# Mean square of the third normalisation moved from VectorE statistics to ScalarE squares with an accumulator, and GpSimd inverse root behind its own semaphores

A Trainium2 kernel in raw Bass, reviewed for correctness before it was run.

## The reference

~~~python
import numpy as np
import jax
import jax.numpy as jnp
def _softmax(x, axis=-1):
    return jax.nn.softmax(x, axis=axis)
def _gelu(x):
    return jax.nn.gelu(x, approximate=True)
def _silu(x):
    return jax.nn.silu(x)
def _sigmoid(x):
    return jax.nn.sigmoid(x)
def _layernorm(x, axis=-1, eps=1e-05):
    m = jnp.mean(x, axis=axis, keepdims=True)
    v = jnp.var(x, axis=axis, keepdims=True)
    return (x - m) / jnp.sqrt(v + eps)
def _scatter_add(tgt, idx, src, axis=0):
    return tgt.at[idx].add(src)
def _segment_sum(src, seg, n):
    return jax.ops.segment_sum(src, seg, n)
kernel_name = 'mk_cond_seq_d2_seqx_r8_16bda9'
def setup_inputs(seed: int=0):
    np.random.seed(seed)
    _w = jnp.asarray
    def _rec_inputs():
        import jax
        import jax.numpy as jnp
        _rk = jax.random.key(seed)
        x = 7.22e-05 + 1 * jax.random.normal(jax.random.fold_in(_rk, 1), (4, 256, 256), jnp.float32)
        _lenS = 256 - jax.random.randint(jax.random.fold_in(_rk, 7), (4,), 0, max(1, 256 // 4) + 1, jnp.int32)
        _lenS2 = 256 - jax.random.randint(jax.random.fold_in(_rk, 8), (4,), 0, max(1, 256 // 4) + 1, jnp.int32)
        cond_2048 = 0.0061147 + 1.02565 * jax.random.normal(jax.random.fold_in(_rk, 11), (4, 256), jnp.float32)
        pos_BxS = jnp.broadcast_to(jnp.arange(256, dtype=jnp.int32), (4, 256))
        _validS = jnp.arange(256)[None, :] < _lenS[:, None]
        _validS2 = jnp.arange(256)[None, :] < _lenS2[:, None]
        _causal = jnp.tril(jnp.ones((256, 256), dtype=bool))
        mask_1x1xSxS_ff0 = jnp.where(jnp.ones((1, 1, 256, 256), dtype=bool), 0.0, -1000000000.0).astype(jnp.float32)
        mask_Bx1xSxS_bf1 = jnp.ones((4, 1, 256, 256), dtype=bool)
        return (x, cond_2048, pos_BxS, mask_1x1xSxS_ff0, mask_Bx1xSxS_bf1)
    x, cond_2048, pos_BxS, mask_1x1xSxS_ff0, mask_Bx1xSxS_bf1 = _rec_inputs()
    def _L0_cond_setup():
        import jax, jax.numpy as jnp
        import numpy as np
        B, L, C, H = (2, 256, 256, 16)
        COND = 256
        HID = 4 * C
        LN_EPS = 1e-06
        def _ln(x):
            m = jnp.mean(x, axis=-1, keepdims=True)
            v = jnp.mean((x - m) ** 2, axis=-1, keepdims=True)
            return (x - m) / jnp.sqrt(v + LN_EPS)
        def _gelu_tanh(u):
            c = np.sqrt(2.0 / np.pi).astype(np.float32)
            return 0.5 * u * (1.0 + jnp.tanh(c * (u + 0.044715 * u ** 3)))
        key = jax.random.key(seed)
        ks = jax.random.split(key, 8)
        s = 0.02
        return {'x': jax.random.normal(ks[0], (B, L, C), jnp.float32), 'cond_BD': jax.random.normal(ks[1], (B, COND), jnp.float32), 'attn_bias': jnp.zeros((1, 1, L, L), jnp.float32), 'Wqkv': jax.random.normal(ks[2], (3 * C, C), jnp.float32) * s, 'q_bias': jnp.zeros((C,), jnp.float32), 'v_bias': jnp.zeros((C,), jnp.float32), 'scale_mul_log': jnp.full((1, H, 1, 1), np.log(4.0), jnp.float32), 'Wproj': jax.random.normal(ks[3], (C, C), jnp.float32) * s, 'bproj': jnp.zeros((C,), jnp.float32), 'Wada': jax.random.normal(ks[4], (6 * C, COND), jnp.float32) * s, 'bada': jnp.zeros((6 * C,), jnp.float32), 'Wfc1': jax.random.normal(ks[5], (HID, C), jnp.float32) * s, 'bfc1': jnp.zeros((HID,), jnp.float32), 'Wfc2': jax.random.normal(ks[6], (C, HID), jnp.float32) * s, 'bfc2': jnp.zeros((C,), jnp.float32)}
    _L0_cond_all = _L0_cond_setup()
    _L0_cond_in = {k: v for k, v in _L0_cond_all.items() if k in ('Wqkv', 'q_bias', 'v_bias', 'scale_mul_log', 'Wproj', 'bproj', 'Wada', 'bada', 'Wfc1', 'bfc1', 'Wfc2', 'bfc2')}
    del _L0_cond_all
    def _L1_cond_setup():
        import jax, jax.numpy as jnp
        import numpy as np
        D_MODEL = 256
        D_HEAD = 64
        N_HEADS = D_MODEL // D_HEAD
        EPS_NORM = 1e-06
        EPS_COS = 1e-06
        ROPE_BASE = 10000.0
        NEG_INF = -1e+30
        def _rms_norm(x, scale, eps):
            mean_sq = jnp.mean(jnp.square(x), axis=-1, keepdims=True)
            return x * (scale * jax.lax.rsqrt(mean_sq + eps))
        def _scale_for_cosine_sim(q, k, scale, eps):
            sqrt_scale = jnp.sqrt(scale)
            sq = jnp.sum(jnp.square(q), axis=-1, keepdims=True)
            sk = jnp.sum(jnp.square(k), axis=-1, keepdims=True)
            return (q * (sqrt_scale * jax.lax.rsqrt(sq + eps)), k * (sqrt_scale * jax.lax.rsqrt(sk + eps)))
        def _rope(q, k):
            l, e = (q.shape[-2], q.shape[-1])
            half = e // 2
            inv_freq = 1.0 / ROPE_BASE ** (jnp.arange(0, half, dtype=jnp.float32) / half)
            theta = jnp.arange(l, dtype=jnp.float32)[:, None] * inv_freq[None, :]
            cos, sin = (jnp.cos(theta), jnp.sin(theta))
            def rot(t):
                t1, t2 = (t[..., :half], t[..., half:])
                return jnp.concatenate([t1 * cos - t2 * sin, t1 * sin + t2 * cos], axis=-1)
            return (rot(q), rot(k))
        key = jax.random.key(seed)
        ks = jax.random.split(key, 6)
        n, l = (4, 128)
        x = jax.random.normal(ks[0], (n, l, D_MODEL), dtype=jnp.float32)
        pos = jnp.broadcast_to(jnp.arange(l, dtype=jnp.int32)[None, :], (n, l))
        mask = jnp.ones((n, 1, l, l), dtype=bool)
        cond = jax.random.normal(ks[1], (n, D_MODEL), dtype=jnp.float32)
        norm_w = jax.random.normal(ks[2], (D_MODEL, D_MODEL), dtype=jnp.float32) * 0.02
        qkv_w = jax.random.normal(ks[3], (3 * D_MODEL, D_MODEL), dtype=jnp.float32) * 0.02
        scale = jnp.full((N_HEADS,), 10.0, dtype=jnp.float32)
        out_w = jax.random.normal(ks[4], (D_MODEL, D_MODEL), dtype=jnp.float32) * 0.02
        return {'x': x, 'pos': pos, 'mask': mask, 'cond': cond, 'norm_w': norm_w, 'qkv_w': qkv_w, 'scale': scale, 'out_w': out_w}
    _L1_cond_all = _L1_cond_setup()
    _L1_cond_in = {k: v for k, v in _L1_cond_all.items() if k in ('norm_w', 'qkv_w', 'scale', 'out_w')}
    del _L1_cond_all
    return {'x': x, 'cond_2048': cond_2048, 'pos_BxS': pos_BxS, 'mask_1x1xSxS_ff0': mask_1x1xSxS_ff0, 'mask_Bx1xSxS_bf1': mask_Bx1xSxS_bf1, 'L0_cond_Wqkv': _L0_cond_in['Wqkv'], 'L0_cond_q_bias': _L0_cond_in['q_bias'], 'L0_cond_v_bias': _L0_cond_in['v_bias'], 'L0_cond_scale_mul_log': _L0_cond_in['scale_mul_log'], 'L0_cond_Wproj': _L0_cond_in['Wproj'], 'L0_cond_bproj': _L0_cond_in['bproj'], 'L0_cond_Wada': _L0_cond_in['Wada'], 'L0_cond_bada': _L0_cond_in['bada'], 'L0_cond_Wfc1': _L0_cond_in['Wfc1'], 'L0_cond_bfc1': _L0_cond_in['bfc1'], 'L0_cond_Wfc2': _L0_cond_in['Wfc2'], 'L0_cond_bfc2': _L0_cond_in['bfc2'], 'L1_cond_norm_w': _L1_cond_in['norm_w'], 'L1_cond_qkv_w': _L1_cond_in['qkv_w'], 'L1_cond_scale': _L1_cond_in['scale'], 'L1_cond_out_w': _L1_cond_in['out_w']}
def reference(x, cond_2048, pos_BxS, mask_1x1xSxS_ff0, mask_Bx1xSxS_bf1, L0_cond_Wqkv, L0_cond_q_bias, L0_cond_v_bias, L0_cond_scale_mul_log, L0_cond_Wproj, L0_cond_bproj, L0_cond_Wada, L0_cond_bada, L0_cond_Wfc1, L0_cond_bfc1, L0_cond_Wfc2, L0_cond_bfc2, L1_cond_norm_w, L1_cond_qkv_w, L1_cond_scale, L1_cond_out_w):
    import jax
    import jax.numpy as jnp
    def _L0_cond_ref(x, cond_BD, attn_bias, Wqkv, q_bias, v_bias, scale_mul_log, Wproj, bproj, Wada, bada, Wfc1, bfc1, Wfc2, bfc2):
        import jax, jax.numpy as jnp
        import numpy as np
        B, L, C, H = (2, 256, 256, 16)
        COND = 256
        HID = 4 * C
        LN_EPS = 1e-06
        def _ln(x):
            m = jnp.mean(x, axis=-1, keepdims=True)
            v = jnp.mean((x - m) ** 2, axis=-1, keepdims=True)
            return (x - m) / jnp.sqrt(v + LN_EPS)
        def _gelu_tanh(u):
            c = np.sqrt(2.0 / np.pi).astype(np.float32)
            return 0.5 * u * (1.0 + jnp.tanh(c * (u + 0.044715 * u ** 3)))
        Bs, Lx, Cx = x.shape
        D = Cx // H
        ada = (jax.nn.silu(cond_BD) @ Wada.T + bada).reshape(Bs, 1, 6, Cx)
        gamma1, gamma2, scale1, scale2, shift1, shift2 = [ada[:, :, i, :] for i in range(6)]
        def attn(xin):
            qkv_bias = jnp.concatenate([q_bias, jnp.zeros_like(q_bias), v_bias])
            qkv = (xin @ Wqkv.T + qkv_bias).reshape(Bs, Lx, 3, H, D)
            qkv = jnp.transpose(qkv, (2, 0, 3, 1, 4))
            q, k, v = (qkv[0], qkv[1], qkv[2])
            sm = jnp.exp(jnp.minimum(scale_mul_log, jnp.log(jnp.float32(100.0))))
            qn = q / jnp.maximum(jnp.linalg.norm(q, axis=-1, keepdims=True), 1e-12) * sm
            kn = k / jnp.maximum(jnp.linalg.norm(k, axis=-1, keepdims=True), 1e-12)
            scores = jnp.einsum('bhqd,bhkd->bhqk', qn, kn) + attn_bias
            p = jax.nn.softmax(scores, axis=-1)
            o = jnp.einsum('bhqk,bhkd->bhqd', p, v)
            o = jnp.transpose(o, (0, 2, 1, 3)).reshape(Bs, Lx, Cx)
            return o @ Wproj.T + bproj
        x = x + attn(_ln(x) * (scale1 + 1.0) + shift1) * gamma1
        h = _gelu_tanh((_ln(x) * (scale2 + 1.0) + shift2) @ Wfc1.T + bfc1)
        x = x + (h @ Wfc2.T + bfc2) * gamma2
        return x
    def _L1_cond_ref(x, pos, mask, cond, norm_w, qkv_w, scale, out_w):
        import jax, jax.numpy as jnp
        import numpy as np
        D_MODEL = 256
        D_HEAD = 64
        N_HEADS = D_MODEL // D_HEAD
        EPS_NORM = 1e-06
        EPS_COS = 1e-06
        ROPE_BASE = 10000.0
        NEG_INF = -1e+30
        def _rms_norm(x, scale, eps):
            mean_sq = jnp.mean(jnp.square(x), axis=-1, keepdims=True)
            return x * (scale * jax.lax.rsqrt(mean_sq + eps))
        def _scale_for_cosine_sim(q, k, scale, eps):
            sqrt_scale = jnp.sqrt(scale)
            sq = jnp.sum(jnp.square(q), axis=-1, keepdims=True)
            sk = jnp.sum(jnp.square(k), axis=-1, keepdims=True)
            return (q * (sqrt_scale * jax.lax.rsqrt(sq + eps)), k * (sqrt_scale * jax.lax.rsqrt(sk + eps)))
        def _rope(q, k):
            l, e = (q.shape[-2], q.shape[-1])
            half = e // 2
            inv_freq = 1.0 / ROPE_BASE ** (jnp.arange(0, half, dtype=jnp.float32) / half)
            theta = jnp.arange(l, dtype=jnp.float32)[:, None] * inv_freq[None, :]
            cos, sin = (jnp.cos(theta), jnp.sin(theta))
            def rot(t):
                t1, t2 = (t[..., :half], t[..., half:])
                return jnp.concatenate([t1 * cos - t2 * sin, t1 * sin + t2 * cos], axis=-1)
            return (rot(q), rot(k))
        n, l, d = x.shape
        skip = x
        ada = cond @ norm_w.T + 1.0
        h = _rms_norm(x, ada[:, None, :], EPS_NORM)
        qkv = h @ qkv_w.T
        qkv = qkv.reshape(n, l, 3, N_HEADS, D_HEAD)
        qkv = jnp.transpose(qkv, (2, 0, 3, 1, 4))
        q, k, v = (qkv[0], qkv[1], qkv[2])
        q, k = _scale_for_cosine_sim(q, k, scale[:, None, None], EPS_COS)
        q, k = _rope(q, k)
        scores = jnp.einsum('bhle,bhme->bhlm', q, k)
        scores = jnp.where(mask, scores, NEG_INF)
        attn = jax.nn.softmax(scores, axis=-1)
        o = jnp.einsum('bhlm,bhme->bhle', attn, v)
        o = jnp.transpose(o, (0, 2, 1, 3)).reshape(n, l, d)
        return o @ out_w.T + skip
    x = _L0_cond_ref(x, cond_2048, mask_1x1xSxS_ff0, L0_cond_Wqkv, L0_cond_q_bias, L0_cond_v_bias, L0_cond_scale_mul_log, L0_cond_Wproj, L0_cond_bproj, L0_cond_Wada, L0_cond_bada, L0_cond_Wfc1, L0_cond_bfc1, L0_cond_Wfc2, L0_cond_bfc2)
    x = _L1_cond_ref(x, pos_BxS, mask_Bx1xSxS_bf1, cond_2048, L1_cond_norm_w, L1_cond_qkv_w, L1_cond_scale, L1_cond_out_w)
    return x
_drawn_inputs = setup_inputs
def setup_inputs(seed=0):
    import zlib
    import numpy as np
    out = dict(_drawn_inputs(seed))
    spreads = {'L0_cond_q_bias': (0.0, 0.8),
     'L0_cond_v_bias': (0.0, 0.8),
     'L0_cond_scale_mul_log': (1.3862943649291992, 0.6),
     'L0_cond_bproj': (0.0, 0.373),
     'L0_cond_bada': (0.0, 0.409),
     'L0_cond_bfc1': (0.0, 0.8),
     'L0_cond_bfc2': (0.0, 0.355),
     'L1_cond_scale': (10.0, 0.6)}
    factors = {'L0_cond_Wqkv': 8.0,
     'L0_cond_Wproj': 5.885,
     'L1_cond_norm_w': 6.821,
     'L1_cond_qkv_w': 3.693,
     'L1_cond_out_w': 3.65}
    for name, (base, spread) in spreads.items():
        noise = np.random.default_rng([zlib.crc32(name.encode()), seed]).standard_normal(out[name].shape)
        drawn = base * np.exp(spread * noise) if base else spread * noise
        out[name] = jnp.asarray(drawn.astype(out[name].dtype))
    for name, factor in factors.items():
        out[name] = (out[name] * factor).astype(out[name].dtype)
    return out
~~~

## The kernel before

This version passed the check below.

Parts that the change does not touch are left out, as marked.

~~~python
from contextlib import ExitStack
import numpy as np
import concourse.bass as bass
from concourse import mybir
F32 = mybir.dt.float32
F32R = mybir.dt.float32r
BF16 = mybir.dt.bfloat16
I32 = mybir.dt.int32
ALU = mybir.AluOpType
ACT = mybir.ActivationFunctionType
AX = mybir.AxisListType
P = 128
B, L, C = 4, 256, 256
NT = B * L // P
TB = L // P
FC = C // P
H0, D0 = 16, C // 16
PAIRS = H0 // 2
SLOT = 64
H1, D1 = 4, C // 4
HID = 4 * C
HC = HID // P
LN_EPS = 1e-6
LOG100 = float(np.log(np.float32(100.0)))
NEG = -1e30
RING = 3
R_QK, R_V, R_PF, R_SML, R_SC = 0, 512, 768, 1280, 1296
R_END = 1300
R_KZERO = C
FILL = 2
ORDER = [(name, *map(int, filter(None, rest.split(".")))) for name, _, rest in (word.partition(":") for word in """
# ... lines 32 to 69 left out
FIRST_SCORE = min(i for i, step in enumerate(ORDER) if step[0] == "max0")
# ... lines 71 to 117 left out
class Ring:
    def __init__(self, order):
        self.number, self.emptied = {}, {}
        counts = {"dve": 0, "act": 0}
        for step in order:
            for key, engine in units_of(step):
                assert key not in self.number, key
                self.number[key] = len(self.number)
                counts[engine] += 1
                self.emptied[key] = (engine, counts[engine])
        self.keys = list(self.number)
def positions(order, kinds):
    out = {}
    for step in order:
        if step[0] in kinds:
            out[(kinds.index(step[0]), step[1])] = len(out)
    return out
def build(nc, x, wqkv, wproj, wada, wfc1, wfc2, wnorm, wqkv1, wout1, cols, rows, rope, bias, mask, out):
    ring_plan = Ring(ORDER)
    stat_no = positions(ORDER, ["stats0", "stats1", "stats2"])
    norm_keys = [key[1:] for key in ring_plan.keys if key[0] == "xT"]
    norm_no = {key: n for n, key in enumerate(norm_keys)}
    with ExitStack() as ctx:
        def sb(name, shape, dt=F32):
            return ctx.enter_context(nc.sbuf_tensor(name, shape, dt))
        def sem(name):
            return ctx.enter_context(nc.semaphore(name))
        xs = sb("xs", [P, NT, C])
        x2 = sb("x2", [P, NT, C])
        wqkv_hi, wqkv_lo = (sb(n, [P, FC, 3 * C], F32R) for n in ("wqkv_hi", "wqkv_lo"))
        wp_hi, wp_lo = (sb(n, [P, FC, C], F32R) for n in ("wp_hi", "wp_lo"))
        wo_hi, wo_lo = (sb(n, [P, FC, C], F32R) for n in ("wo_hi", "wo_lo"))
        stage_a = sb("stage_a", [P, FC * 6 * C])
        stage_b = sb("stage_b", [P, 2048])
        gam = sb("gam", [P, B, 2 * C])
        stack = sb("stack", [P, TB, 2 * H0, SLOT], F32R)
        qstk = sb("qstk", [P, 2, PAIRS, L], F32R)
        kstk = sb("kstk", [P, 2, PAIRS, L], F32R)
# ... lines 156 to 179 left out
        sqs = sb("sqs", [P, 2 * H1])
        half_neg = sb("half_neg", [P, TB])
        half_pos = sb("half_pos", [P, H1])
        bnst = sb("bnst", [P, 3, B, TB, 6])
        mv = sb("mv", [P, 3, B, TB, 2])
        ve = sb("ve", [P, 3, B, TB])
        rstd = sb("rstd", [P, 3, B, TB])
        zero_col = sb("zero_col", [P, 1])
        ss = sb("ss", [P, TB, 2 * H0])
        rn = sb("rn", [P, TB, 2 * H0])
        nt = sb("nt", [P, TB, 2 * H0])
        nm = sb("nm", [P, TB, 2, PAIRS])
        shp = sb("shp", [P, TB, 2, 2, PAIRS])
        rv = sb("rv", [P, 4, 4])
        nm1 = sb("nm1", [P, 2, H1])
        sums1 = sb("sums1", [P, 2, H1])
        inv1 = sb("inv1", [P, 2, H1])
        cnt = sb("cnt", [P, 1])
        flag = sb("flag", [1, 1], I32)
        term = stage_a[:, 2048:2048 + C]
        at = stage_a[:, 2304:2304 + FC * L].rearrange("p (f n) -> p f n", f=FC)
        shs = stage_a[0:4 * PAIRS, 2816:2816 + L]
        wnorm_sb = gam[:, 0, :].rearrange("p (f n) -> p f n", f=FC)
        mask_u8 = o_tok[:, :, :].rearrange("p t n -> p (t n)").bitcast(mybir.dt.uint8)\
            .rearrange("p (b t k) -> p b t k", b=B, t=TB)
        sel_f = o_raw[:, 1, :].rearrange("p (h n) -> p h n", h=H1)
        gam_rows = o_raw[0:2 * B, 0, :]
        wgam_sb = stage_a[:, 0:1024].rearrange("p (f n) -> p f n", f=FC)
        wada_sb = stage_a[:, 1024:3072].rearrange("p (k f s n) -> p k f s n", k=2, f=FC, s=2)
        gam_bias = x2[0:2 * B, 0:2, :].rearrange("p t n -> p (t n)")
        rope_a = stage_a[:, 0:1024].rearrange("p (t n) -> p t n", t=2)
        rope_b = stage_a[:, 1024:2048].rearrange("p (t n) -> p t n", t=2)
        stack_flat = stack[:, :, :, :].rearrange("p t h s -> p t (h s)")
        h_hi = (qstk[:, 0], stack_flat[:, 0].rearrange("p (c n) -> p c n", c=HC))
        h_lo = (qstk[:, 1], stack_flat[:, 1].rearrange("p (c n) -> p c n", c=HC))
        w1_hi, w1_lo = (w1_sb[:, k, :].rearrange("p (f n) -> p f n", f=FC) for k in range(2))
        w2_hi, w2_lo = kstk[:, 0], kstk[:, 1]
# ... lines 217 to 224 left out
        psx = ctx.enter_context(nc.psum_tensor("psx", [P, 2, 2, TB, L], F32))
        ring = ctx.enter_context(nc.psum_tensor("ring", [P, RING, 512], F32))
        pv = ctx.enter_context(nc.psum_tensor("pv", [P, 512], F32))
        s_col, s_row, s_bias, s_mask, s_rope, s_norm, s_wada, s_wada2, s_wq, s_wp, s_w1, s_w2, s_wq1, s_wo = (
            sem(f"in_{n}") for n in ("col", "row", "bias", "mask", "rope", "norm", "wada", "wada_rest", "wq", "wp",
                                     "w1", "w2", "wq1", "wo"))
        s_x = [sem(f"in_x{b}") for b in range(B)]
        s_gam = sem("in_gamma_bias")
        kbias_zero = sem("k_bias_zero")
        mask_ready = sem("mask_ready")
        const_ready = sem("const_ready")
        ring_full = sem("ring_full")
        ring_dve, ring_act = sem("ring_emptied_by_vector"), sem("ring_emptied_by_scalar")
        silu_exp, silu_ready, silu2_ready = sem("silu_exp"), sem("silu_ready"), sem("silu_twice_ready")
        rows_hi, rows_ready = sem("gamma_rows_added"), sem("gamma_rows_ready")
        sml_min = sem("scale_mul_log_clamped")
        mod_ready = sem("mod_ready")
        scales_ready = sem("scales_ready")
        flag_ready = sem("flag_ready")
        w_hi, w_lo_d, w_lo_p = sem("weights_hi"), sem("weights_lo_vector"), sem("weights_lo_pool")
        xb_ready = sem("x_bias_ready")
        x2_ready, x2b_ready, x3_ready = sem("x2_ready"), sem("x2_bias_ready"), sem("x3_ready")
        stats_ready, rstd_ready = sem("stats_ready"), sem("rstd_ready")
        xh_ready, xmt_ready, xm_ready = sem("xh_ready"), sem("xmt_ready"), sem("xm_ready")
        sq_ready, seed_ready, rn_ready = sem("sq_ready"), sem("seed_ready"), sem("rn_ready")
        qn_ready, stk_hi, stk_lo = sem("qn_ready"), sem("stack_hi"), sem("stack_lo")
        stk_hi_first = sem("stack_hi_first")
        nm_ready, shp_ready, shift_in = sem("negmax_ready"), sem("shift_ready"), sem("shift_in")
        s_full, exp_done = sem("scores_full"), sem("exp_done")
        pv_full, pv_taken = sem("pv_full"), sem("pv_taken")
        at_ready = sem("heads_ready")
        sq1_ready, seed1_ready, rn1_ready = sem("sq1_ready"), sem("seed1_ready"), sem("rn1_ready")
        cos_done, rope_done = sem("cos_done"), sem("rope_done")
        max1_ready, diag_ready, heads1_hi = sem("max1_ready"), sem("diag_ready"), sem("heads1_hi")
        h_hi_ready, h_lo_ready = sem("h_hi_ready"), sem("h_lo_ready")
        s_out = sem("out_stored")
        dve_step, pool_step = sem("vector_step"), sem("pool_step")
        block = ctx.enter_context(nc.Block())
        def full(key):
            return ring_full, ring_plan.number[key] + 1
        def emptied(key):
            engine, value = ring_plan.emptied[key]
            return (ring_dve if engine == "dve" else ring_act), value
        def bank(key):
            return ring[:, ring_plan.number[key] % RING, :]
        def previous_in_bank(key):
            n = ring_plan.number[key] - RING
            return ring_plan.keys[n] if n >= 0 else None
        def stepper(eng, s):
            count = [0]
            def step(ins):
                count[0] += 1
                ins.then_inc(s, 1)
                eng.wait_ge(s, count[0])
            return step
# ... lines 280 to 283 left out
        def _(sp):
            def load_x(b):
                sp.dma_start(xs[:, TB * b:TB * b + TB, :].rearrange("p t n -> p (t n)"), x[b]).then_inc(s_x[b], 16)
            sp.dma_start(col[:, :], cols).then_inc(s_col, 16)
            load_x(0)
# ... lines 289 to 328 left out
        def _(pool):
            g = nc.gpsimd
            step = stepper(pool, pool_step)
            g.memset(half_neg[:, :], -0.5)
            g.memset(half_pos[:, :], 0.5)
            g.memset(zero_col[:, :], 0.0)
# ... lines 335 to 340 left out
            def rstd_of(kind, b):
                pool.wait_ge(stats_ready, stat_no[(kind, b)] + 1)
                g.tensor_tensor(rstd[:, kind, b, :], ve[:, kind, b, :], half_neg[:, 0:TB], ALU.pow)\
                 .then_inc(rstd_ready, 1)
            def inverse_root(seeded, b, n):
                pool.wait_ge(seeded, b + 1)
                y, x_, t = rn[:, :, 0:n], ss[:, :, 0:n], nt[:, :, 0:n]
                for _ in range(3):
                    step(g.tensor_tensor(t, x_, y, ALU.mult))
                    step(g.tensor_tensor(t, t, y, ALU.mult))
                    step(g.tensor_scalar(t, t, -0.5, 1.5, ALU.mult, ALU.add))
                    step(g.tensor_tensor(y, y, t, ALU.mult))
            for step_ in ORDER:
                name, b = step_[0], step_[1] if len(step_) > 1 else None
                i_ = step_[2] if len(step_) > 2 else None
                if name == "const_stack":
                    step(g.memset(stack[:, :, :, 48:64].bitcast(F32), 0.0))
                    g.memset(stack[:, :, H0:2 * H0, 48:50].bitcast(F32), 1.0).then_inc(const_ready, 1)
                if name == "const_v":
                    step(g.memset(vs[:, :, :, :, 16:32], 0.0))
                    g.memset(vs[:, :, :, :, 16:17], 1.0).then_inc(const_ready, 1)
                if name == "const_sel":
                    step(g.memset(sel_f, 0.0))
                    for j in range(2):
                        step(g.affine_select(out=sel_f, in_=sel_f, compare_op=ALU.not_equal,
                                             fill=1.0, base=-H1 * j, pattern=[[-1, H1], [0, P]],
                                             channel_multiplier=1))
                    g.tensor_copy(sel[:, :, :], sel_f).then_inc(const_ready, 1)
                if name == "mask":
                    pool.wait_ge(s_mask, 16)
                    g.tensor_scalar(mask_add[:, :, :, :], mask_u8, -1.0, -NEG, ALU.add, ALU.mult)\
                     .then_inc(mask_ready, 1)
                if name in ("stats0", "stats1", "stats2"):
                    rstd_of(int(name[-1]), b)
                if name == "square0":
                    t = TB * b + i_
                    pool.wait_ge(*emptied(("qk", t)))
                    if t >= TB:
                        pool.wait_ge(stk_hi, t - TB + 1)
                        pool.wait_ge(stk_lo, t - TB + 1)
                    g.tensor_tensor(qn[:, t % TB, :], qk[:, t % TB, :], qk[:, t % TB, :], ALU.mult)\
                     .then_inc(sq_ready, 1)
                if name == "root0":
                    inverse_root(seed_ready, b, 2 * H0)
                    if b == 0:
                        pool.wait_ge(scales_ready, 1)
                    g.tensor_tensor(rn[:, :, 0:H0], rn[:, :, 0:H0], sm[:, :].unsqueeze(1).to_broadcast([P, TB, H0]),
                                    ALU.mult).then_inc(rn_ready, 1)
                if name == "xbias0":
                    tiles = slice(TB * b, TB * b + TB)
                    pool.wait_ge(*emptied(("gam", b)))
                    pool.wait_ge(xh_ready, norm_no[(0, b)] + 1)
                    if b >= 1:
                        pool.wait_ge(x2b_ready, b)
                    step(g.tensor_tensor(term, gam[:, b, 0:C], row[:, R_PF:R_PF + C], ALU.mult))
                    g.tensor_tensor(xs[:, tiles, :], xs[:, tiles, :], term.unsqueeze(1).to_broadcast([P, TB, C]),
                                    ALU.add).then_inc(xb_ready, 1)
                if name == "xbias1":
                    tiles = slice(TB * b, TB * b + TB)
                    pool.wait_ge(xb_ready, b + 1)
                    step(g.tensor_tensor(term, gam[:, b, C:2 * C], row[:, R_PF + C:R_PF + 2 * C], ALU.mult))
                    pool.wait_ge(x2_ready, b + 1)
                    g.tensor_tensor(xs[:, tiles, :], x2[:, tiles, :], term.unsqueeze(1).to_broadcast([P, TB, C]),
                                    ALU.add).then_inc(x2b_ready, 1)
                if name == "split_w1":
                    pool.wait_ge(w_hi, 4)
                    g.tensor_tensor(w1_lo, stage_a[:, 0:FC * HID].rearrange("p (f n) -> p f n", f=FC),
                                    w1_hi, ALU.subtract).then_inc(w_lo_p, 1)
                if name == "split_w2":
                    pool.wait_ge(w_hi, 5)
                    g.tensor_tensor(w2_lo, stage_b[:, :].rearrange("p (f n) -> p f n", f=HC),
                                    w2_hi, ALU.subtract).then_inc(w_lo_p, 1)
                if name == "split_wqkv1":
                    pool.wait_ge(w_hi, 6)
                    g.tensor_tensor(wqkv_lo[:, :, :], stage_a[:, 0:FC * 3 * C].rearrange("p (f n) -> p f n", f=FC),
                                    wqkv_hi[:, :, :], ALU.subtract).then_inc(w_lo_p, 1)
                if name == "split_wout1":
                    pool.wait_ge(w_hi, 7)
                    g.tensor_tensor(wo_lo[:, :, :], stage_b[:, 0:FC * C].rearrange("p (f n) -> p f n", f=FC),
                                    wo_hi[:, :, :], ALU.subtract).then_inc(w_lo_p, 1)
                if name == "square1":
                    t = TB * b + i_
                    if t >= TB:
                        pool.wait_ge(*full(("T1", t - TB)))
                    pool.wait_ge(*emptied(("qk1", t)))
                    g.tensor_tensor(qn[:, t % TB, :], qk[:, t % TB, :], qk[:, t % TB, :], ALU.mult)\
                     .then_inc(sq1_ready, 1)
                if name == "root1":
                    inverse_root(seed1_ready, b, 2 * H1)
                    g.tensor_tensor(rn[:, :, 0:2 * H1], rn[:, :, 0:2 * H1],
                                    sqs[:, :].unsqueeze(1).to_broadcast([P, TB, 2 * H1]), ALU.mult).then_inc(rn1_ready, 1)
                if name == "cos":
                    t = TB * b + i_
                    if t == 0:
                        pool.wait_ge(s_rope, 16)
                        pool.wait_ge(w_hi, 6)
                        pool.wait_ge(w_lo_p, 3)
                    pool.wait_ge(*emptied(("qk1", t)))
                    if t >= TB:
                        pool.wait_ge(rope_done, t - TB + 1)
                    g.tensor_tensor(rope_a[:, t % 2, :].rearrange("p (g d) -> p g d", d=D1 // 2),
                                    qk[:, t % TB, :].rearrange("p (g d) -> p g d", d=D1 // 2),
                                    rope_sb[:, t % TB, 0:1, :].to_broadcast([P, 4 * H1, D1 // 2]),
                                    ALU.mult).then_inc(cos_done, 1)
                if name == "key_scales":
                    pool.wait_ge(s_row, 32)
                    g.tensor_tensor(sqs[:, 0:H1], row[:, R_SC:R_SC + H1], half_pos[:, 0:H1], ALU.pow)
                    step(g.tensor_tensor(sqs[:, H1:2 * H1], row[:, R_SC:R_SC + H1], half_pos[:, 0:H1], ALU.pow))
        @block.scalar
        def _(act):
# ... lines 451 to 454 left out
            def modulate(kind, b):
# ... lines 456 to 465 left out
                for f in range(FC):
                    if kind == 2:
                        ins = a.activation(xmt[:, f, :], src[:, f, :], ACT.Identity, bias=0.0,
                                           scale=mod[:, 8 + f, b:b + 1])
                    else:
                        ins = a.activation(xmt[:, f, :], src[:, f, :], ACT.Identity,
                                           bias=mod[:, 4 + 2 * kind + f, b:b + 1],
                                           scale=mod[:, 2 * kind + f, b:b + 1])
                ins.then_inc(ring_act, 1)
            def exps(n, free):
                act.wait_ge(s_full, n + 1)
# ... lines 477 to 480 left out
                act.wait_ge(*full(key))
                act.wait_ge(*full(read_before))
                src = bank(key).rearrange("p (f n) -> p f n", f=FC)
                a.activation(at[:, :, :], src, ACT.Copy)
                a.activation(at_hi[:, :, :], src, ACT.Copy).then_inc(ring_act, 1)
            def take_o(b, u):
                k = 2 * b + u
                act.wait_ge(pv_full, 4 * b + 2 * u + 2)
                if k >= 2:
                    act.wait_ge(*full(("oT", (k - 2) // 2, k % 2)))
                else:
                    act.wait_ge(const_ready, 4)
                    act.wait_ge(flag_ready, 1)
                    act.wait_ge(rows_ready, 1)
                a.activation(o_raw[:, k % 2, :], pv[:, :], ACT.Copy).then_inc(pv_taken, 1)
            for step_ in ORDER:
                name, b = step_[0], step_[1] if len(step_) > 1 else None
                i_ = step_[2] if len(step_) > 2 else None
                if name == "silu":
                    act.wait_ge(s_col, 16)
                    a.activation(silu[:, 0, :], col[:, 0:FC * B], ACT.Exp, scale=-1.0).then_inc(silu_exp, 1)
                if name == "head_scales":
                    act.wait_ge(sml_min, 1)
                    a.activation(sm[:, :], sm[:, :], ACT.Exp).then_inc(scales_ready, 1)
                if name == "split_wqkv0":
                    split_hi(s_wq, 16, wqkv_hi[:, b, :], stage_b[:, 3 * C * b:3 * C * (b + 1)])
                if name == "split_wproj":
                    split_hi(s_wp, 16, wp_hi[:, :, :], stage_b[:, FC * 3 * C:FC * 4 * C].rearrange("p (f n) -> p f n", f=FC))
                if name in ("normed0", "normed1", "normed2"):
                    modulate(int(name[-1]), b)
                if name == "gamma":
                    act.wait_ge(*full(("gam", b)))
                    if b == 0:
                        act.wait_ge(*full(("ada2",)))
                    a.activation(gam[:, b, :], bank(("gam", b)), ACT.Copy, scale=0.5).then_inc(ring_act, 1)
                if name == "hi0":
                    t = TB * b + i_
# ... lines 518 to 543 left out
                if name == "score0":
                    n = PAIRS * b + i_
                    exps(n, (n - 4) // 2 + 1 if n >= 4 else 0)
                if name == "take0":
                    take_o(b, i_)
# ... lines 549 to 609 left out
                if name == "exp1":
# ... lines 611 to 616 left out
                    for i in range(2):
                        for f in range(FC):
                            ins = a.activation(weights_q[m % 2][:, i, f, :], psx[:, n % 2, i, f, :], ACT.Exp,
                                               bias=nm1[:, m % 2, 2 * i + f:2 * i + f + 1],
                                               accum_out=sums1[:, m % 2, 2 * i + f:2 * i + f + 1])
                    ins.then_inc(exp_done, 1)
                if name == "turnp1":
                    key = ("P1", b, i_, 0)
# ... lines 625 to 633 left out
                if name == "heads1":
                    act.wait_ge(pv_full, 4 * B + b + 1)
                    act.wait_ge(*full(("pj", B - 1) if b == 0 else ("po", b - 1)))
                    a.activation(at_hi[:, :, :], pv[:, :].rearrange("p (f n) -> p f n", f=FC), ACT.Copy)\
                     .then_inc(heads1_hi, 1)
        @block.tensor
        def _(pe):
# ... lines 641 to 646 left out
            def three(dst, lhs, rhs, start, stop):
                mm(dst, lhs[0], rhs[0], start=start, stop=False)
                mm(dst, lhs[0], rhs[1], start=False, stop=False)
                return mm(dst, lhs[1], rhs[0], start=False, stop=stop)
            def transposes(dst, sources, idt=None):
                for i, src in enumerate(sources):
                    last = nc.tensor.transpose(dst[:, i * P:(i + 1) * P], src, ident[:, :])
# ... lines 654 to 925 left out
            pe.wait_ge(const_ready, 1)
            walk(ORDER[:FIRST_SCORE], False)
            pe.wait_ge(*emptied(("flag",)))
            bias_flag = nc.tensor.value_load(flag[0:1, 0:1], min_val=0, max_val=1 << 20)
            with nc.tensor.If(bias_flag == 0):
                walk(ORDER[FIRST_SCORE:], False)
            with nc.tensor.If(bias_flag != 0):
                walk(ORDER[FIRST_SCORE:], True)
        @block.vector
        def _(dve):
            v = nc.vector
            step = stepper(dve, dve_step)
            def adaptive(key, firsts, with_norm):
                dve.wait_ge(*full(key))
                src = bank(key)[:, 0:10 * B].rearrange("p (j n) -> p j n", n=B)
                for j in firsts:
                    last = v.tensor_tensor(mod[:, j:j + 2, :], src[:, j:j + 2, :],
                                           col[:, 8 + j:10 + j].unsqueeze(2).to_broadcast([P, 2, B]), ALU.add)
                    if j < 4:
                        step(last)
                if with_norm:
                    last = v.tensor_scalar(mod[:, 8:10, :], src[:, 8:10, :], 1.0, None, ALU.add)
                last.then_inc(ring_dve, 1)
                dve.wait_ge(*emptied(key))
                v.tensor_scalar(mod[:, firsts[0]:firsts[0] + 2, :], mod[:, firsts[0]:firsts[0] + 2, :], 1.0, None,
                                ALU.add).then_inc(mod_ready, 1)
            def split_lo(n, hi, lo, src):
                dve.wait_ge(w_hi, n)
                v.tensor_tensor(lo, src, hi, ALU.subtract).then_inc(w_lo_d, 1)
            def seed(b, n, least, seeded):
                y, x_, t = rn[:, :, 0:n], ss[:, :, 0:n], nt[:, :, 0:n]
                step(least)
                step(v.tensor_scalar(t.bitcast(I32), x_.bitcast(I32), 1, None, ALU.logical_shift_right))
                v.tensor_scalar(y.bitcast(I32), t.bitcast(I32), -1.0, float(0x5f3759df), ALU.mult, ALU.add)\
                 .then_inc(seeded, 1)
            def statistics(kind, b, src):
                for i in range(TB):
                    step(v.bn_stats(bnst[:, kind, b, i, :], src[:, TB * b + i, :]))
                for i in range(TB):
                    step(v.bn_aggr(mv[:, kind, b, i, :], bnst[:, kind, b, i, :]))
                if kind < 2:
                    v.tensor_scalar(ve[:, kind, b, :], mv[:, kind, b, :, 1], LN_EPS, None, ALU.add).then_inc(stats_ready, 1)
                else:
                    step(v.tensor_tensor(ve[:, kind, b, :], mv[:, kind, b, :, 0], mv[:, kind, b, :, 0], ALU.mult))
                    v.scalar_tensor_tensor(ve[:, kind, b, :], ve[:, kind, b, :], LN_EPS, mv[:, kind, b, :, 1],
                                           ALU.add, ALU.add).then_inc(stats_ready, 1)
            def normalise(kind, b, src):
                n = norm_no[(kind, b)]
                dve.wait_ge(rstd_ready, stat_no[(kind, b)] + 1)
                if n >= 1:
                    dve.wait_ge(*full(("xT",) + norm_at[n - 1]))
                for i in range(TB):
                    mean = mv[:, kind, b, i, 0:1] if kind < 2 else zero_col[:, :]
                    ins = v.tensor_scalar(xh[:, i, :], src[:, TB * b + i, :], mean, rstd[:, kind, b, i:i + 1],
                                          ALU.subtract, ALU.mult)
                ins.then_inc(xh_ready, 1)
            def split_norm(kind, b):
                n = norm_no[(kind, b)]
                dve.wait_ge(*emptied(("xT", kind, b)))
                if n >= 2:
                    dve.wait_ge(*full(last_matmul_of_norm(*norm_at[n - 2])))
                step(v.tensor_copy(xm_hi[:, n % 2], xmt[:, :, :]))
                v.tensor_tensor(xm_lo[:, n % 2], xmt[:, :, :], xm_hi[:, n % 2], ALU.subtract).then_inc(xm_ready, 1)
            def row_max(b, p, par):
                key = ("mx", b, p, par)
                dve.wait_ge(*full(key))
                if b >= 1 and (p, par) == (0, 0):
# ... lines 993 to 995 left out
            def token_major_output(b, u):
# ... lines 997 to 1007 left out
                for half in range(2):
                    h = 8 * u + 4 * half
                    ins = v.tensor_tensor(ot[:, :, h:h + 4, :], src[:, 2 * half:2 * half + 2, :, 0:D0],
                                          rv[:, 2 * half:2 * half + 2, :].unsqueeze(3).to_broadcast([P, TB, 4, D0]),
                                          ALU.mult)
                ins.then_inc(ring_dve, 1)
            def negative_max(m):
                dve.wait_ge(*emptied(("mx", m, PAIRS - 1, 1)))
# ... lines 1016 to 1029 left out
            for step_ in ORDER:
# ... lines 1031 to 1033 left out
                if name == "silu":
                    dve.wait_ge(silu_exp, 1)
                    step(v.tensor_scalar(silu[:, 1, :], silu[:, 0, :], 1.0, None, ALU.add))
                    step(v.reciprocal(silu[:, 0, :], silu[:, 1, :]))
                    v.tensor_tensor(silu[:, 2, :], silu[:, 0, :], col[:, 0:FC * B], ALU.mult).then_inc(silu_ready, 1)
                    dve.wait_ge(silu_ready, 1)
                    v.tensor_copy(silu2[:, :, :].rearrange("p f (r b) -> p f r b", r=2),
# ... lines 1041 to 1043 left out
                if name == "head_scales":
                    dve.wait_ge(s_row, 32)
                    v.tensor_scalar(sm[:, :], row[:, R_SML:R_SML + H0], LOG100, None, ALU.min).then_inc(sml_min, 1)
                if name == "ada":
                    adaptive(("ada",), (0, 4), False)
# ... lines 1049 to 1053 left out
                if name == "bias_count":
                    dve.wait_ge(s_bias, 16)
                    step(v.tensor_scalar(bias_sb[:, :, :], bias_sb[:, :, :], -3.0e38, None, ALU.max))
                    v.tensor_scalar(o_raw[:, 0, :], bias_sb[:, :, :].rearrange("p t n -> p (t n)"), 0.0, None,
                                    ALU.not_equal, ALU.add, accum_out=cnt[:, :]).then_inc(flag_ready, 1)
                if name == "ada_rest":
                    adaptive(("ada2",), (2, 6), True)
# ... lines 1061 to 1091 left out
                if name == "v0":
# ... lines 1093 to 1097 left out
                    for i in range(TB):
                        ins = v.tensor_tensor(vs[:, b % 3, i, :, 0:D0],
                                              bank(("v", b))[:, i * C:(i + 1) * C].rearrange("p (a d) -> p a d", d=D0),
                                              row[:, R_V:R_V + C].rearrange("p (a d) -> p a d", d=D0), ALU.add)
                    ins.then_inc(ring_dve, 1)
                if name == "sums0":
                    if b >= 1:
# ... lines 1105 to 1113 left out
                if name == "unit0":
                    t = TB * b + i_
                    dve.wait_ge(rn_ready, b + 1)
                    v.tensor_tensor(qn[:, t % TB, :].rearrange("p (h d) -> p h d", d=D0),
                                    qk[:, t % TB, :].rearrange("p (h d) -> p h d", d=D0),
                                    rn[:, t % TB, :].unsqueeze(2).to_broadcast([P, 2 * H0, D0]), ALU.mult)\
                     .then_inc(qn_ready, 1)
                if name == "lo0":
# ... lines 1122 to 1140 left out
                if name == "proj0":
# ... lines 1142 to 1144 left out
                    batch = slice(TB * b, TB * b + TB)
                    v.tensor_tensor(x2[:, batch, :], bank(("pj", b)).rearrange("p (t n) -> p t n", t=TB), gam1, ALU.mult)\
                     .then_inc(ring_dve, 1)
                    dve.wait_ge(*emptied(("pj", b)))
                    dve.wait_ge(xb_ready, b + 1)
                    v.tensor_tensor(x2[:, batch, :], x2[:, batch, :], xs[:, batch, :], ALU.add).then_inc(x2_ready, 1)
                if name == "stats1":
                    dve.wait_ge(x2_ready, b + 1)
                    statistics(1, b, x2)
                if name == "gelu":
                    n = (HC // 2) * b + i_
                    dve.wait_ge(h_hi_ready, n + 1)
                    v.tensor_tensor(h_lo[b % 2][:, 2 * i_:2 * i_ + 2, :],
                                    gelu_u[:, n % 4, :].rearrange("p (a n) -> p a n", a=2),
                                    h_hi[b % 2][:, 2 * i_:2 * i_ + 2, :], ALU.subtract).then_inc(h_lo_ready, 1)
                if name == "fc2":
                    dve.wait_ge(*full(("f2", b)))
                    dve.wait_ge(x2b_ready, b + 1)
                    batch = slice(TB * b, TB * b + TB)
                    gam2 = gam[:, b, C:2 * C].unsqueeze(1).to_broadcast([P, TB, C])
                    v.tensor_tensor(x2[:, batch, :], bank(("f2", b)).rearrange("p (t n) -> p t n", t=TB), gam2, ALU.mult)\
                     .then_inc(ring_dve, 1)
                    dve.wait_ge(*emptied(("f2", b)))
                    v.tensor_tensor(xs[:, batch, :], x2[:, batch, :], xs[:, batch, :], ALU.add).then_inc(x3_ready, 1)
                if name == "stats2":
                    dve.wait_ge(x3_ready, b + 1)
                    statistics(2, b, xs)
                if name == "rsums1":
                    if b >= 1:
                        dve.wait_ge(rn1_ready, b)
                    for t in tiles:
                        dve.wait_ge(sq1_ready, t + 1)
                        ins = v.tensor_reduce(ss[:, t % TB, 0:2 * H1], qn[:, t % TB, :].rearrange("p (h d) -> p h d", d=D1),
                                          AX.X, ALU.add)
                    step(ins)
                    if b >= 1:
                        dve.wait_ge(rope_done, TB * b)
                    seed(b, 2 * H1, v.tensor_scalar(ss[:, :, 0:2 * H1], ss[:, :, 0:2 * H1], 1e-6, None, ALU.add),
                         seed1_ready)
                if name == "rope":
                    t = TB * b + i_
                    x_ = qk[:, t % TB, :].rearrange("p (g d) -> p g d", d=D1 // 2)
                    bb = rope_b[:, t % 2, :].rearrange("p (g d) -> p g d", d=D1 // 2)
                    if t == 0:
                        dve.wait_ge(s_rope, 16)
                        dve.wait_ge(w_lo_p, 3)
                        dve.wait_ge(w_hi, 6)
                    dve.wait_ge(*emptied(("qk1", t)))
                    step(v.tensor_tensor(bb, x_, rope_sb[:, t % TB, 1:2, :].to_broadcast([P, 4 * H1, D1 // 2]), ALU.mult))
                    dve.wait_ge(cos_done, t + 1)
                    a4 = rope_a[:, t % 2, :].rearrange("p (h s d) -> p h s d", s=2, d=D1 // 2)
                    b4 = rope_b[:, t % 2, :].rearrange("p (h s d) -> p h s d", s=2, d=D1 // 2)
                    r4 = qn[:, t % TB, :].rearrange("p (h s d) -> p h s d", s=2, d=D1 // 2)
                    v.tensor_tensor(r4[:, :, 0, :], a4[:, :, 0, :], b4[:, :, 1, :], ALU.subtract)
                    step(v.tensor_tensor(r4[:, :, 1, :], a4[:, :, 1, :], b4[:, :, 0, :], ALU.add))
                    dve.wait_ge(rn1_ready, b + 1)
                    r = qn[:, t % TB, :].rearrange("p (h d) -> p h d", d=D1)
                    v.tensor_tensor(r, r, rn[:, t % TB, 0:2 * H1].unsqueeze(2).to_broadcast([P, 2 * H1, D1]), ALU.mult)\
                     .then_inc(rope_done, 1)
                if name == "max1":
# ... lines 1205 to 1210 left out
                if name == "diag1":
# ... lines 1212 to 1218 left out
                    v.tensor_tensor(diag[:, m % 2].rearrange("p (f i) n -> p f i n", i=2),
                                    ident[:, :].unsqueeze(1).unsqueeze(1).to_broadcast([P, FC, 2, P]),
                                    inv1[:, m % 2, :].rearrange("p (i f) -> p f i", i=2).unsqueeze(3)
                                    .to_broadcast([P, FC, 2, P]), ALU.mult).then_inc(diag_ready, 1)
                if name == "turnp1":
                    key = ("P1", b, i_, 1)
# ... lines 1225 to 1237 left out
                if name == "proj1":
                    dve.wait_ge(*full(("po", b)))
                    batch = slice(TB * b, TB * b + TB)
                    v.tensor_tensor(x2[:, batch, :], bank(("po", b)).rearrange("p (t n) -> p t n", t=TB), xs[:, batch, :],
                                    ALU.add).then_inc(ring_dve, 1)
_INS = ["x", "wqkv", "wproj", "wada", "wfc1", "wfc2", "wnorm", "wqkv1", "wout1", "cols", "rows", "rope", "bias", "mask"]
def kernel(x, cond_2048, pos_BxS, mask_1x1xSxS_ff0, mask_Bx1xSxS_bf1, L0_cond_Wqkv, L0_cond_q_bias, L0_cond_v_bias,
# ... lines 1245 to 1278 left out
    for name in _INS:
        a = np.ascontiguousarray(given[name])
        arrays[f"in_{name}"] = a
        args.append(nc.dram_tensor(f"in_{name}", a.shape, mybir.dt.from_np(a.dtype), kind="ExternalInput").ap())
    out = nc.dram_tensor("out_0", (B, P, TB * C), F32, kind="ExternalOutput").ap()
# ... lines 1284 to 1287 left out
~~~

## The change

The second block's RMS norm needs only the mean square of each token, so the bn_stats and bn_aggr chain on VectorE is replaced. ScalarE squares each 256-wide row with scale 1/16 and sums it through `accum_out`, which yields the mean square directly in `mv[:, 2, b, i, 0:1]`. GpSimd adds the epsilon and raises to the power -0.5. Two new semaphores, `ms_ready` and `rrms_ready`, carry the handoffs, which takes work off the busy VectorE and shortens the dependent chain.

~~~diff
--- before.py
+++ after.py
@@ -133,9 +133,9 @@
             out[(kinds.index(step[0]), step[1])] = len(out)
     return out
 def build(nc, x, wqkv, wproj, wada, wfc1, wfc2, wnorm, wqkv1, wout1, cols, rows, rope, bias, mask, out):
     ring_plan = Ring(ORDER)
-    stat_no = positions(ORDER, ["stats0", "stats1", "stats2"])
+    stat_no = positions(ORDER, ["stats0", "stats1"])
     norm_keys = [key[1:] for key in ring_plan.keys if key[0] == "xT"]
     norm_no = {key: n for n, key in enumerate(norm_keys)}
     with ExitStack() as ctx:
         def sb(name, shape, dt=F32):
@@ -194,8 +194,9 @@
         nm1 = sb("nm1", [P, 2, H1])
         sums1 = sb("sums1", [P, 2, H1])
         inv1 = sb("inv1", [P, 2, H1])
         cnt = sb("cnt", [P, 1])
+        squares = sb("squares", [P, C])
         flag = sb("flag", [1, 1], I32)
         term = stage_a[:, 2048:2048 + C]
         at = stage_a[:, 2304:2304 + FC * L].rearrange("p (f n) -> p f n", f=FC)
         shs = stage_a[0:4 * PAIRS, 2816:2816 + L]
@@ -244,8 +245,9 @@
         w_hi, w_lo_d, w_lo_p = sem("weights_hi"), sem("weights_lo_vector"), sem("weights_lo_pool")
         xb_ready = sem("x_bias_ready")
         x2_ready, x2b_ready, x3_ready = sem("x2_ready"), sem("x2_bias_ready"), sem("x3_ready")
         stats_ready, rstd_ready = sem("stats_ready"), sem("rstd_ready")
+        ms_ready, rrms_ready = sem("mean_square_ready"), sem("inverse_rms_ready")
         xh_ready, xmt_ready, xm_ready = sem("xh_ready"), sem("xmt_ready"), sem("xm_ready")
         sq_ready, seed_ready, rn_ready = sem("sq_ready"), sem("seed_ready"), sem("rn_ready")
         qn_ready, stk_hi, stk_lo = sem("qn_ready"), sem("stack_hi"), sem("stack_lo")
         stk_hi_first = sem("stack_hi_first")
@@ -369,10 +371,14 @@
                 if name == "mask":
                     pool.wait_ge(s_mask, 16)
                     g.tensor_scalar(mask_add[:, :, :, :], mask_u8, -1.0, -NEG, ALU.add, ALU.mult)\
                      .then_inc(mask_ready, 1)
-                if name in ("stats0", "stats1", "stats2"):
+                if name in ("stats0", "stats1"):
                     rstd_of(int(name[-1]), b)
+                if name == "stats2":
+                    pool.wait_ge(ms_ready, b + 1)
+                    step(g.tensor_scalar(ve[:, 2, b, :], mv[:, 2, b, :, 0], 1.0, LN_EPS, ALU.mult, ALU.add))
+                    g.tensor_tensor(rstd[:, 2, b, :], ve[:, 2, b, :], half_neg[:, 0:TB], ALU.pow).then_inc(rrms_ready, 1)
                 if name == "square0":
                     t = TB * b + i_
                     pool.wait_ge(*emptied(("qk", t)))
                     if t >= TB:
@@ -495,8 +501,14 @@
                 a.activation(o_raw[:, k % 2, :], pv[:, :], ACT.Copy).then_inc(pv_taken, 1)
             for step_ in ORDER:
                 name, b = step_[0], step_[1] if len(step_) > 1 else None
                 i_ = step_[2] if len(step_) > 2 else None
+                if name == "stats2":
+                    act.wait_ge(x3_ready, b + 1)
+                    for i in range(TB):
+                        ins = a.activation(squares[:, :], xs[:, TB * b + i, :], ACT.Square, scale=1.0 / 16.0,
+                                           accum_out=mv[:, 2, b, i, 0:1])
+                    ins.then_inc(ms_ready, 1)
                 if name == "silu":
                     act.wait_ge(s_col, 16)
                     a.activation(silu[:, 0, :], col[:, 0:FC * B], ACT.Exp, scale=-1.0).then_inc(silu_exp, 1)
                 if name == "head_scales":
@@ -962,17 +974,15 @@
                 for i in range(TB):
                     step(v.bn_stats(bnst[:, kind, b, i, :], src[:, TB * b + i, :]))
                 for i in range(TB):
                     step(v.bn_aggr(mv[:, kind, b, i, :], bnst[:, kind, b, i, :]))
-                if kind < 2:
-                    v.tensor_scalar(ve[:, kind, b, :], mv[:, kind, b, :, 1], LN_EPS, None, ALU.add).then_inc(stats_ready, 1)
-                else:
-                    step(v.tensor_tensor(ve[:, kind, b, :], mv[:, kind, b, :, 0], mv[:, kind, b, :, 0], ALU.mult))
-                    v.scalar_tensor_tensor(ve[:, kind, b, :], ve[:, kind, b, :], LN_EPS, mv[:, kind, b, :, 1],
-                                           ALU.add, ALU.add).then_inc(stats_ready, 1)
+                v.tensor_scalar(ve[:, kind, b, :], mv[:, kind, b, :, 1], LN_EPS, None, ALU.add).then_inc(stats_ready, 1)
             def normalise(kind, b, src):
                 n = norm_no[(kind, b)]
-                dve.wait_ge(rstd_ready, stat_no[(kind, b)] + 1)
+                if kind == 2:
+                    dve.wait_ge(rrms_ready, b + 1)
+                else:
+                    dve.wait_ge(rstd_ready, stat_no[(kind, b)] + 1)
                 if n >= 1:
                     dve.wait_ge(*full(("xT",) + norm_at[n - 1]))
                 for i in range(TB):
                     mean = mv[:, kind, b, i, 0:1] if kind < 2 else zero_col[:, :]
@@ -1165,11 +1175,8 @@
                     v.tensor_tensor(x2[:, batch, :], bank(("f2", b)).rearrange("p (t n) -> p t n", t=TB), gam2, ALU.mult)\
                      .then_inc(ring_dve, 1)
                     dve.wait_ge(*emptied(("f2", b)))
                     v.tensor_tensor(xs[:, batch, :], x2[:, batch, :], xs[:, batch, :], ALU.add).then_inc(x3_ready, 1)
-                if name == "stats2":
-                    dve.wait_ge(x3_ready, b + 1)
-                    statistics(2, b, xs)
                 if name == "rsums1":
                     if b >= 1:
                         dve.wait_ge(rn1_ready, b)
                     for t in tiles:
~~~

## The check

The check is the build for the chip, then a run in the instruction-level simulator with its race detector on. The run must end, and the outputs must be finite and agree with the reference within bounds. The ways it can end:

A. it passes
B. a data race: two accesses to the same memory (SBUF, PSUM or DRAM) that nothing orders, a PSUM bank conflict among them
C. a semaphore race: a wait that different increments can meet, or an increment or clear that is not ordered with a wait and can change what the wait sees
D. deadlock or hang: instructions wait on each other for ever, whether the build finds the cycle, the simulator stops, or the run times out
E. NaN or inf turns up in an output or on the way
F. wrong values: finite, but they differ from the reference by more than the check allows
G. a read of memory that was never written or still holds another tile's data, or an access out of bounds
H. the build refuses the kernel: no space, an operand or instruction that the hardware rules do not allow, or a check of the builder such as low-precision accumulation
I. the chip stops the program with an error

## The review, before the run

**Semaphore counts.** `stat_no` now numbers only `stats0` and `stats1`. The increments of `stats_ready` and `rstd_ready` lose their kind 2 share as well, because VectorE no longer runs `statistics(2, ...)` and GpSimd no longer calls `rstd_of(2, b)`. Numbers and counts still agree.

`ms_ready` gets one increment per batch, on the second activation, and GpSimd waits for `b + 1`. `rrms_ready` gets one increment per batch, and `normalise` waits for `b + 1`. Each has a single incrementing engine. The `ring_act` and `ring_dve` counts are untouched.

**xs.** VectorE writes it in `fc2` with `.then_inc(x3_ready, 1)`, and ScalarE waits `act.wait_ge(x3_ready, b + 1)`. VectorE drops its own wait on `x3_ready`. Its read in `normalise` is still ordered through `x3_ready`, `ms_ready` and `rrms_ready`. Safe.

**mv, ve, rstd.** ScalarE writes only column 0 of `mv[:, 2, b, i]`, and only column 0 is read. The unwritten column 1 and the kind 2 part of `bnst` have no reader. GpSimd's `ve` write is followed by `step` before the pow reads it. `zero_col` is still covered by GpSimd's program order ahead of `rrms_ready`, and `half_neg` by the `step` before the pow. The completion of the second activation also covers the first, the same pattern the exp loop uses with `sums1`.

**Numerics.** (x/16)² summed over 256 columns is exactly the mean square. `accum_out` overwrites, as the existing `sums1` use shows, so no zeroing is needed. The Trainium skill's page "ScalarE: Activation LUTs" lists square with a 1 ULP budget. The epsilon is unchanged at 1e-6.

**Deadlock.** ScalarE now blocks at `stats2`. VectorE already waited there for its own `x3_ready`, so `fc2` of that batch comes earlier in `ORDER`. A cycle would need another engine, such as TensorE before it issues `f2`, to wait on a later ScalarE step. Part of its walk is not shown, so this is unlikely but not fully closed.

**Space.** `squares` costs 1 KiB per partition. The many overlays on `stage_a`, `o_raw` and `gam` suggest SBUF is nearly full. My estimate is a little above 200 KiB of about 208, so a refusal is possible.

**squares.** This is the place that deserves the least trust. Both trips of `for i in range(TB)` write the whole of `squares[:, :]` from ScalarE:

`ins = a.activation(squares[:, :], xs[:, TB * b + i, :], ACT.Square, ...)`

There is no semaphore between trip 0 and trip 1. Only the last activation increments `ms_ready`, and ScalarE never waits on it. The two 128 x 256 writes therefore form a write-after-write pair with nothing but program order between them. Across batches an order may exist, for example through whatever VectorE happened to wait for before the next `fc2`.

Elsewhere GpSimd and VectorE do not rely on program order for such pairs:
- GpSimd puts a `step` between the two overlapping memsets of `stack`, and between those of `vs`.
- `xbias1` waits on GpSimd's own `xb_ready` before it rewrites `term`.
- `xbias0` waits on GpSimd's own `x2b_ready` for the same reason.
- VectorE waits on its own `rope_done` before `seed` rewrites `rn`.

The second and fourth order a read before a later write on one engine. A kernel tuned for time would hardly carry them unless the detector treats instructions of one engine as overlapping. The Trainium skill's page "VectorE: DVE Perf Modes" likewise says the pipeline drain does not make a same-engine read-after-write safe.

That nobody reads `squares` keeps the values right, but it does not order the writes. Indexing the scratch by `i` and by batch, or waiting after each activation, would close it. If the detector accepts in-order writes of one engine, the version should pass.

Chances: A 25, B 60, C 2, D 4, E 1, F 1, G 1, H 5, I 1.

Forecast: B.

## The result

The version failed with a data race.

~~~text
RaceCondition: Single-core race (core 0)
WRITE(squares) without proper synchronization with prior op WRITE(squares) which is Activation instruction #149, but this WRITE is only synchronized with Activation instructions through #148.
Prior Instruction I-846 : ACT Activation wait:S[x3_ready]>=1 out=[dt.float32@squares_set:[[256, 128], [1, 256]], dt.float32@mv_set+32:[[48, 128], [1, 1]]] in=[dt.float32@xs_set:[[2048, 128], [1, 256]], 0, 0.0625, 0] func=ActivationFunctionType.Square 
Current Instruction I-847 : ACT Activation out=[dt.float32@squares_set:[[256, 128], [1, 256]], dt.float32@mv_set+34:[[48, 128], [1, 1]]] in=[dt.float32@xs_set+256:[[2048, 128], [1, 256]], 0, 0.0625, 0] func=ActivationFunctionType.Square  update:S[mean_square_ready]++1
~~~

## The repair

A later version passed the same check. Against the failing version:

~~~diff
--- before.py
+++ after.py
@@ -189,19 +189,19 @@
         rn = sb("rn", [P, TB, 2 * H0])
         nt = sb("nt", [P, TB, 2 * H0])
         nm = sb("nm", [P, TB, 2, PAIRS])
         shp = sb("shp", [P, TB, 2, 2, PAIRS])
         rv = sb("rv", [P, 4, 4])
         nm1 = sb("nm1", [P, 2, H1])
         sums1 = sb("sums1", [P, 2, H1])
         inv1 = sb("inv1", [P, 2, H1])
         cnt = sb("cnt", [P, 1])
-        squares = sb("squares", [P, C])
+        squares = sb("squares", [P, TB, C])
         flag = sb("flag", [1, 1], I32)
         term = stage_a[:, 2048:2048 + C]
         at = stage_a[:, 2304:2304 + FC * L].rearrange("p (f n) -> p f n", f=FC)
         shs = stage_a[0:4 * PAIRS, 2816:2816 + L]
         wnorm_sb = gam[:, 0, :].rearrange("p (f n) -> p f n", f=FC)
         mask_u8 = o_tok[:, :, :].rearrange("p t n -> p (t n)").bitcast(mybir.dt.uint8)\
             .rearrange("p (b t k) -> p b t k", b=B, t=TB)
         sel_f = o_raw[:, 1, :].rearrange("p (h n) -> p h n", h=H1)
         gam_rows = o_raw[0:2 * B, 0, :]
@@ -498,20 +498,22 @@
                     act.wait_ge(const_ready, 4)
                     act.wait_ge(flag_ready, 1)
                     act.wait_ge(rows_ready, 1)
                 a.activation(o_raw[:, k % 2, :], pv[:, :], ACT.Copy).then_inc(pv_taken, 1)
             for step_ in ORDER:
                 name, b = step_[0], step_[1] if len(step_) > 1 else None
                 i_ = step_[2] if len(step_) > 2 else None
                 if name == "stats2":
                     act.wait_ge(x3_ready, b + 1)
+                    if b >= 1:
+                        act.wait_ge(ms_ready, b)
                     for i in range(TB):
-                        ins = a.activation(squares[:, :], xs[:, TB * b + i, :], ACT.Square, scale=1.0 / 16.0,
+                        ins = a.activation(squares[:, i, :], xs[:, TB * b + i, :], ACT.Square, scale=1.0 / 16.0,
                                            accum_out=mv[:, 2, b, i, 0:1])
                     ins.then_inc(ms_ready, 1)
                 if name == "silu":
                     act.wait_ge(s_col, 16)
                     a.activation(silu[:, 0, :], col[:, 0:FC * B], ACT.Exp, scale=-1.0).then_inc(silu_exp, 1)
                 if name == "head_scales":
                     act.wait_ge(sml_min, 1)
                     a.activation(sm[:, :], sm[:, :], ACT.Exp).then_inc(scales_ready, 1)
                 if name == "split_wqkv0":
~~~

## Which parts matter

Each of these was run through the same check:

- only the part of the repair at lines 198 to 198 (from `squares = sb("squares", [P, C])`) of the failing version: was refused by the build ("AssertionError: activation free size mismatch: AP[0] has 512 elements per partition, AP[1] has 256 elements per partition /   line 1291, in kernel: build(nc, *args, out) /   line 455, in build: @block.scalar")
- only the part of the repair at lines 507 to 508 (from `for i in range(TB):`) of the failing version: was refused by the build ("IndexError: too many indices for AP: access pattern is 2-dimensional, but 3 were indexed /   line 1293, in kernel: build(nc, *args, out) /   line 455, in build: @block.scalar")

## Why

**Fault.** One ScalarE scratch tile is written twice in a row, and no semaphore separates the two writes. The declaration is `squares = sb("squares", [P, C])`. The loop `for i in range(TB):`, with `TB` equal to 2, gives both trips the same output, `squares[:, :]`. Only the last activation carries `ins.then_inc(ms_ready, 1)`, and ScalarE waits on nothing between the trips.

**How the message comes about.** The offsets identify the two instructions. `mv` is `[P, 3, B, TB, 2]`, so `mv[:, 2, 0, 0, 0:1]` starts at element 2·4·2·2 = 32, and `mv[:, 2, 0, 1, 0:1]` starts at 34.

- I-846 writes `mv_set+32` and waits for `x3_ready` at 1, so it is batch 0, trip 0.
- I-847 writes `mv_set+34`, reads `xs_set+256` and increments `mean_square_ready`, so it is batch 0, trip 1.

Both write 128 rows of 256 elements starting at `squares_set`. The detector knows that Activation instructions are finished through #148. The earlier write is #149, and I-847 carries no wait that would cover it. Program order on ScalarE is not accepted as completion. The `mv` outputs and `xs` inputs of the two trips are disjoint, so `squares` is the only overlap.

**Repair.** Two edits remove the reported pair, and they work only together:

- `squares = sb("squares", [P, TB, C])` gives each trip a slice.
- `squares[:, i, :]` makes each trip use its slice.

The declaration alone was refused, because `squares[:, :]` then has 512 elements per partition against 256 of input. The block at lines 507 to 508 alone was refused, because it puts three indices on a two-dimensional tile. Neither partial run reached the race detector. They show that the two edits depend on each other, and nothing about ordering.

The third edit is `act.wait_ge(ms_ready, b)` under `if b >= 1`. It handles reuse from one batch to the next, when both slices are written again. `ms_ready` reaches `b` on the last activation of batch b - 1, so that batch is finished before batch b overwrites it. This is a different pair from the reported one, and it lies later in the program than the point where the failing run stopped.

This is a cure: the writes within a batch no longer share bytes, and a real wait orders the rewrite in the next batch. No check is relaxed.

**Not settled.** Whether the cross-batch wait is needed was not run. Batch b may already be ordered through `rrms_ready`, VectorE's `normalise` and `x3_ready`, but that depends on the step order, which is left out. Whether keeping one shared tile and waiting after every activation would pass is also not run.

## On a chip

Probably only the checker objects: no code shown reads `squares`, so the order of its two writes cannot reach an output, and the sums that matter go to separate columns of `mv`. This rests on the code. The skill page "VectorE: DVE Perf Modes" measures harm from an unsynchronised same-engine read-after-write, and nothing shown measures a write-after-write on ScalarE.

## The review in hindsight

The review was right in both letter and place. The deciding step was "The two 128 x 256 writes therefore form a write-after-write pair with nothing but program order between them." It then asked how the rest of the kernel treats such pairs instead of assuming that a scratch tile without readers is harmless. The closest evidence was GpSimd's `step` between the two overlapping memsets of `stack`, which is also a write after a write on one engine.

Its proposed cure, "Indexing the scratch by `i` and by batch, or waiting after each activation", is close to the repair, which indexes by `i` and waits once per batch from the second batch on.

One side risk did not come about. The review put SBUF at "a little above 200 KiB of about 208" and called a refusal possible. The failing version built with the extra 1 KiB, and the repaired one passed with 2 KiB. That did not affect the forecast.

## What to carry to other kernels

When an instruction off TensorE gains an output that nobody reads, treat that output as a buffer like any other: list every write to it and find the wait or explicit drain between each two that share bytes. In this check, program order did not count for two ScalarE writes to the same bytes; the repair used separate slices within a batch and a semaphore wait between batches. Check reuse within the inner loop and reuse on the next outer trip separately, since an increment on the last inner instruction orders nothing inside the loop. When a scratch tile gains a dimension, change its declaration and every use together, because either change alone was refused by the build here.
